# A change to a kernel

A Trainium2 kernel in raw Bass. Each change is traced through the code before it is run; then its result is given, and at the end why.

## The inputs

From the reference program:

~~~python
kernel_name = 'mk_adaln_ffn_d1_seqx_r2_1dd338'
~~~

The reference program's inputs, by name, type and shape:

~~~text
x: float32 [4, 1024, 512]
cond_512: float32 [4, 256]
L0_cond_W: float32 [1536, 512]
L0_cond_b: float32 [512]
L0_ffn_w1: float32 [2048, 512]
L0_ffn_b1: float32 [2048]
L0_ffn_w2: float32 [512, 2048]
L0_ffn_b2: float32 [512]
~~~

## The kernel

This version passes the check below. Parts that the changes do not touch are left out, as marked.

~~~python
from contextlib import ExitStack
import concourse.bass as bass
from concourse import mybir
ALU = mybir.AluOpType
ACT = mybir.ActivationFunctionType
AX = mybir.AxisListType
F32 = mybir.dt.float32
F32R = mybir.dt.float32r
BF16 = mybir.dt.bfloat16
I32 = mybir.dt.int32
I16 = mybir.dt.int16
I8 = mybir.dt.int8
U8 = mybir.dt.uint8
P = 128
TB = 512
EPS = 1e-8
LOWEST = -3.0e38
INT_EDGE = 2.0 ** 31
BANKS = 8
CONDB_AT, B1_AT = 64, 128
def adaln_quantized_ffn(nc, x, cond, cond_w, cond_b, w1, b1, w2, b2, out):
    B, S, D = x.shape
    C = cond.shape[1]
    F = w1.shape[0]
    T = B * S
    NB = T // TB
    KD = D // P
    FT = F // P
    TJ = TB // P
    KC = 2 * KD
    CK = C // P
    Q = P // 4
    SLOTS = NB // 2
    EARLY = NB - 2
    FQ = FT // 4
    WC = 4 * D
    HALF = TB // 2
    HB = FT * TB
    assert S == 2 * TB and D == TB and F == WC and NB == 2 * B == 2 * KD and NB % 4 == 0
    R = 32
    CG = P // R
    TQ = TB // R
    assert CG == KD
# ... lines 44 to 47 left out
    cw_rows = cond_w.rearrange("(k p) o -> p k o", p=P)
    w1_chunks = w1.rearrange("(c j p) d -> c p j d", p=P, j=4)
    w2_chunks = w2.rearrange("(c p) f -> c p f", p=P)
    s2_row = nc.dram_tensor("s2_row", [D], F32, kind="Internal").ap()
    spill = nc.dram_tensor("hidden_spill", [SLOTS, P, HB], F32, kind="Internal").ap()
    with ExitStack() as ctx:
        def sb(name, shape, dt=F32, stack=ctx):
            return stack.enter_context(nc.sbuf_tensor(name, shape, dt))
        def sem(name):
            return ctx.enter_context(nc.semaphore(name))
# ... lines 58 to 63 left out
        xsum = sb("xsum", [P, NB * KD])
        raw_max = sb("raw_max", [P, NB * KD])
        bias1 = sb("bias1", [P, KD, B])
        bias1_inv = sb("bias1_inv", [P, KD, B])
        top1 = sb("top1", [P, B, KD])
        col = sb("col", [P, 1])
        s_in = sb("s_in", [P, 1])
        s_in_inv = sb("s_in_inv", [P, 1])
        wmax = sb("wmax", [P, 2, 4])
        winv = sb("winv", [P, 2, 4])
        sw1 = sb("sw1", [P, FT])
        sw2 = sb("sw2", [P, KD])
        s1 = sb("s1", [P, FT])
        s1_inv = sb("s1_inv", [P, FT])
        qb1 = sb("qb1", [P, FT])
        qb1_t = sb("qb1_t", [P, FT])
        qb1_i = sb("qb1_i", [P, FT], I32)
        hmax = sb("hmax", [P, FT])
        htop = sb("htop", [P, FT])
        s_h = sb("s_h", [P, 1])
        s_h_inv = sb("s_h_inv", [P, 1])
        s_quant = sb("s_quant", [P, FT])
        s2_b = sb("s2_b", [P, D])
        b2_b = sb("b2_b", [P, D])
        steps = sb("steps", [P, 2, 4, TB], I16)
        w1_t = sb("w1_t", [P, FT, KD, P], BF16)
        w2_t = sb("w2_t", [P, FT, D], BF16)
        pool_r = sb("pool_r", [P, NB * 1024])
        pool_q = sb("pool_q", [P, 2 * WC])
        with ExitStack() as first:
            x_in = sb("x_in", [P, 2, TJ * D], F32, first)
            x_hi = sb("x_hi", [P, 2, KD, TB], F32R, first)
            x_lo = sb("x_lo", [P, 2, KD, TB], F32R, first)
# ... lines 97 to 102 left out
        cw_rest = pool_r[:, KD * D:3 * KD * D].rearrange("p (k o) -> p k o", k=KC)
        w_steps = pool_r[:, 3 * KD * D:3 * KD * D + WC // 4].bitcast(I8)
        w_bf = [pool_r[:, 3 * KD * D + WC // 4:3 * KD * D + WC // 4 + WC // 2].bitcast(BF16),
                pool_r[:, WC // 2:WC].bitcast(BF16)]
        rows = pool_r[:, 15 * WC // 4:4 * WC]
        cond_rows = rows[0:B, 0:C].rearrange("b (k p) -> b k p", k=CK)
        condb_rows = rows[0:KD, C:C + P]
        b1_rows = rows[0:FT, C + P:C + 2 * P]
        bias_in = rows[:, 0:(KD + CK) * Q].rearrange("p (k q) -> p k q", q=Q)
        act_q = pool_r[:, :].bitcast(BF16)
        x_res = pool_r
        w_in = pool_q[:, :].rearrange("p (b c) -> p b c", b=2)
        hid_q = [w1_t[:, :, :, :].rearrange("p f k q -> p f (k q)"),
                 pool_q[:, :].bitcast(BF16).rearrange("p (f t) -> p f t", t=TB)]
        bias_parts = steps[:, 0, 0:2, :].bitcast(F32).rearrange("p a b -> p (a b)")
        diag = steps[:, 1, 3, :].bitcast(F32)[:, 0:P]
        w_steps_late = steps[:, 0, 2:4, :].bitcast(I8).rearrange("p a t -> p (a t)")
        w_bf_late = steps[:, :, :, :].bitcast(BF16)[:, 1, :, :].rearrange("p a t -> p (a t)")
        b2_tmp = steps[:, 1, 0:2, :].bitcast(F32).rearrange("p a b -> p (a b)")
        steps_u8 = steps[:, :, :, :].bitcast(U8).rearrange("p a b t -> p (a b t)")
        bank = [ctx.enter_context(nc.psum_tensor(f"bank{i}", [P, 512], F32)) for i in range(BANKS)]
        XT = bank[0:4]
        REL = bank[4:8]
        x0_landed = [sem(f"x0_landed{j}") for j in range(TJ)]
        x_landed = [sem("x_landed0"), sem("x_landed1")]
        cw_landed = [sem(f"cw_landed{k}") for k in range(KD)]
        rest_landed = sem("rest_landed")
        rows_landed = sem("rows_landed")
        b2_landed = sem("b2_landed")
        w_landed = [sem("w_landed0"), sem("w_landed1")]
        zeroed = sem("zeroed")
        ident_ready = sem("ident_ready")
        dve_step = sem("dve_step")
        cols_turned = sem("cols_turned")
        cw_hi_ready = sem("cw_hi_ready")
        cw_lo_ready = sem("cw_lo_ready")
        x_turned = sem("x_turned")
        hi_ready = sem("hi_ready")
        lo_ready = sem("lo_ready")
        rel_done = sem("rel_done")
        rel_taken = sem("rel_taken")
        winv_ready = sem("winv_ready")
        sw_ready = sem("sw_ready")
        w_steps_ready = sem("w_steps_ready")
        w_bf_ready = sem("w_bf_ready")
        w_turned = [sem("w_turned0"), sem("w_turned1")]
        cols_taken = sem("cols_taken")
        mean_ready = sem("mean_ready")
# ... lines 151 to 157 left out
        act_steps_ready = sem("act_steps_ready")
        first_act_ready = sem("first_act_ready")
        s_h_ready = sem("s_h_ready")
        act_q_ready = sem("act_q_ready")
        s2_out = sem("s2_out")
        s2_landed = sem("s2_landed")
        h_done = sem("h_done")
        h_taken = sem("h_taken")
# ... lines 166 to 176 left out
        last_pieces = [(j, bank[TJ + j], slice(0, D)) for j in range(TJ - 1)]
        last_pieces += [(TJ - 1, bank[BANKS - 1], slice(0, D // 2)), (TJ - 1, bank[0], slice(D // 2, D))]
        block = ctx.enter_context(nc.Block())
        @block.sync
        def _(sp):
            def load_x(n, par):
                for c in range(CG):
                    sp.dma_start(x_in[c * R:(c + 1) * R, par, :].rearrange("i (q e) -> i q e", q=TQ),
                                 x_squares[n, c, :, :, :]).then_inc(x_landed[par], 16)
            def load_w(chunks, n, par):
                dst = w_in[:, par, :]
                src = chunks[bass.ds(n, 1)]
                if chunks is w1_chunks:
                    dst = dst.rearrange("p (j d) -> p j d", j=4)
                    src = src.rearrange("a p j d -> (a p) j d")
                else:
                    src = src.rearrange("a p f -> (a p) f")
                sp.dma_start(dst, src).then_inc(w_landed[par], 16)
            for j in range(TJ):
                sp.dma_start(x_in[:, 0, j * D:(j + 1) * D], x_blocks[0, :, j, :]).then_inc(x0_landed[j], 16)
            for k in range(1, KD):
                sp.dma_start(cw_in[:, k, :], cw_turned[0, :, k, :]).then_inc(cw_landed[k], 16)
            sp.dma_start(x_in[:, 1, :].rearrange("p (j d) -> p j d", d=D), x_blocks[1]).then_inc(x_landed[1], 16)
            for par in range(2):
                sp.sem_inc(spilled[par], 16)
                sp.sem_inc(reloaded[par], 16)
            def load_chunk(c):
                if c < KD:
                    load_w(w1_chunks, c, c % 2)
                else:
                    load_w(w2_chunks, c - KD, c % 2)
            def turn_w(c):
                sp.wait_ge(w_bf_ready, c + 1)
                if c < KD:
                    dst = w1_t[:, 4 * c:4 * c + 4, :, :].rearrange("p f k q -> p (f k) q")
                else:
                    dst = w2_t[:, :, (c - KD) * P:(c - KD + 1) * P]
                sp.dma_start_transpose(dst, w_bf[c % 2] if c < EARLY else w_bf_late).then_inc(w_turned[c % 2], 16)
            for c in range(2):
                sp.wait_ge(x_turned, KD * (c + 1))
                load_x(c + 2, c)
                load_chunk(c)
            for n in range(1, NB - 1):
                if n + 3 < NB:
                    sp.wait_ge(x_turned, KD * (n + 2))
                    load_x(n + 3, (n + 1) % 2)
                if n == NB - 4:
                    sp.dma_start(cw_rest[:, 0:KD, :], cw_turned[1]).then_inc(rest_landed, 16)
                    sp.dma_start(cw_rest[:, KD:KC, :], cw_rows[:, 2 * KD:3 * KD, :]).then_inc(rest_landed, 16)
                sp.wait_ge(w_steps_ready, 4 * n)
                load_chunk(n + 1)
                turn_w(n - 1)
            sp.dma_start(b2_b[:, :], b2.partition_broadcast(P)).then_inc(b2_landed, 16)
            for n in range(SLOTS):
                sp.wait_ge(spilled[n % 2], 16 + 16 * FQ * (n // 2))
                for q in range(FQ):
                    sp.wait_ge(h_taken, BANKS + FT * n + 4 * (q + 1))
                    sp.dma_start(spill[n, :, q * 4 * TB:(q + 1) * 4 * TB],
                                 hidden[:, n * HB + q * 4 * TB:n * HB + (q + 1) * 4 * TB]).then_inc(spilled[n % 2], 16)
                if n >= 2:
                    turn_w(EARLY + n - 2)
            sp.wait_ge(sw_ready, NB)
            sp.dma_start(s2_row.rearrange("(c p) -> p c", p=P), sw2[:, :], allow_slow_non_contiguous=True
                         ).then_inc(s2_out, 16)
            sp.wait_ge(s2_out, 16)
            sp.dma_start(s2_b[:, :], s2_row.partition_broadcast(P)).then_inc(s2_landed, 16)
            for i in range(SLOTS):
                sp.wait_ge(h_done, FT * (2 * i + 2))
                sp.wait_ge(xres_landed[i % 2], 16 * (i // 2))
                sp.dma_start(x_res[:, i * WC:(i + 1) * WC].rearrange("p (j d) -> p j d", d=D), x_blocks[i + SLOTS]
                             ).then_inc(xres_landed[i % 2], 16)
            for par in range(2):
                sp.wait_ge(spilled[par], 16 + 16 * FQ * SLOTS // 2)
            def reload(n, it, par):
                sp.wait_ge(reloaded[par], 16 + 16 * FQ * it)
                for q in range(FQ):
                    sp.wait_ge(hid_ready, 2 + FQ * n + q + 1)
                    sp.dma_start(
                        hidden[:, bass.ds(n * HB + q * 4 * TB, 4 * TB)],
                        spill[bass.ds(n, 1), :, q * 4 * TB:(q + 1) * 4 * TB].rearrange("a p c -> (a p) c")
                    ).then_inc(reloaded[par], 16)
            def store(n, slot, blk, par):
                sp.wait_ge(y_taken, 2 + n + 1)
                sp.dma_start(out_blocks[bass.ds(blk, 1), :, :, :].rearrange("a p j d -> (a p) j d"),
                             x_res[:, bass.ds(slot * WC, WC)].rearrange("p (j d) -> p j d", d=D)
                             ).then_inc(stored[par], 16)
            with sp.Fori(0, SLOTS // 2) as it:
                for par in range(2):
                    reload(2 * it + par, it, par)
                for par in range(2):
# ... lines 267 to 269 left out
                    sp.wait_ge(xres_landed[par], 16 * (SLOTS // 2 + it))
                    sp.dma_start(x_res[:, bass.ds(n * WC, WC)].rearrange("p (j d) -> p j d", d=D),
                                 x_blocks[bass.ds(n, 1), :, :, :].rearrange("a p j d -> (a p) j d")
                                 ).then_inc(xres_landed[par], 16)
            for n in range(SLOTS - 1):
                store(n + SLOTS, n, n, n % 2)
            n = SLOTS - 1
            for i, (j, _, cols) in enumerate(last_pieces):
                sp.wait_ge(y_taken, 2 + NB - 1 + i + 1)
                sp.dma_start(out_blocks[n, :, j, cols],
                             x_res[:, n * WC + j * D + cols.start:n * WC + j * D + cols.stop]
                             ).then_inc(stored[1], 16)
            sp.wait_ge(stored[0], 16 * SLOTS)
            sp.wait_ge(stored[1], 16 * (SLOTS - 1 + len(last_pieces)))
        @block.gpsimd
        def _(pool):
            pool.memset(ident[:, :], 0.0).then_inc(zeroed, 1)
            pool.memset(ident_bf[:, :], 0.0).then_inc(zeroed, 1)
            pool.wait_ge(zeroed, 2)
            for m in (ident, ident_bf):
                pool.affine_select(out=m[:, :], in_=m[:, :], compare_op=ALU.not_equal, fill=1.0, base=0,
                                   pattern=[[-1, P]], channel_multiplier=1).then_inc(ident_ready, 1)
            for n in range(2, NB):
                for k in range(KD):
                    pool.wait_ge(hi_ready, KD * n + k + 1)
                    pool.tensor_tensor(x_lo[:, n % 2, k, :], x_t[:, k, :], x_hi[:, n % 2, k, :].bitcast(F32),
                                       ALU.subtract).then_inc(lo_ready, 1)
        @block.tensor
        def _(pe):
            pe.wait_ge(ident_ready, 2)
            def keep_warm(products, moving, free_bank):
                for _ in range(products):
                    pe.matmul(free_bank[:, 0:moving.shape[-1]], ident_bf[:, :], moving, start=True, stop=True)
            def turned_by_pe(n, j, k):
                return pe.transpose(XT[k][:, j * P:(j + 1) * P],
                                    x_in[:, n, j * D:(j + 1) * D].rearrange("p (r k) -> p k r", k=KD)[:, k, :],
                                    ident[:, :])
            def product(n, k, ot, w, v):
                return pe.matmul(REL[ot][:, :], w[:, k, ot * P:(ot + 1) * P], v[:, n % 2, k, :],
                                 start=(k == 0 and w is cw_hi and v is x_hi),
                                 stop=(k == KD - 1 and w is cw_lo))
            def relation(n, ot):
                pe.wait_ge(rel_taken, KD * (n - 1) + ot + 1)
                for k in range(KD):
                    if ot == 0:
                        pe.wait_ge(lo_ready, KD * n + k + 1)
                    for w, v in ((cw_hi, x_hi), (cw_hi, x_lo), (cw_lo, x_hi)):
                        mm = product(n, k, ot, w, v)
                mm.then_inc(rel_done, 1)
            keep_warm(26, ident_bf[:, :], REL[0])
            for j in range(TJ):
                pe.wait_ge(x0_landed[j], 16)
                for k in range(KD):
                    mm = turned_by_pe(0, j, k)
                    if j == TJ - 1:
                        mm.then_inc(x_turned, 1)
                keep_warm(3, ident_bf[:, :], REL[1])
            for k in range(KD - 1):
# ... lines 328 to 350 left out
            for ot in range(KD):
                product(0, k, ot, cw_hi, x_lo)
                product(0, k, ot, cw_lo, x_hi).then_inc(rel_done, 1)
                if ot == 0:
                    pe.wait_ge(x_landed[1], 16)
                    pe.wait_ge(cols_taken, 1)
                    for kk in range(KD):
                        for j in range(TJ):
                            mm = turned_by_pe(1, j, kk)
                        mm.then_inc(x_turned, 1)
            for n in range(1, NB - 1):
                for ot in range(KD):
# ... lines 363 to 382 left out
            def spread_top(count):
                pe.wait_ge(top_ready, count)
                pe.matmul(XT[0][:, 0:P], ones_col[:, 0:1].to_broadcast([P, P]), diag, start=True, stop=True
                          ).then_inc(top_spread, 1)
            warm_w1 = w1_t[:, 0, :, :].rearrange("p k q -> p (k q)")
            pe.wait_ge(rel_taken, NB * KD - 1)
            for par in range(2):
                pe.wait_ge(w_turned[par], 16 * KD // 2)
            keep_warm(4, warm_w1, bank[6])
            spread_top(1)
            keep_warm(5, warm_w1, bank[6])
            def product1(n, ft):
                pe.wait_ge(h_taken, FT * n + ft + 1)
                for k in range(KD):
                    mm = pe.matmul(bank[ft % BANKS][:, :], w1_t[:, ft, k, :],
                                   act_q[:, bass.ds(n * (KD * TB) + k * TB, TB)],
                                   start=(k == 0), stop=(k == KD - 1))
                mm.then_inc(h_done, 1)
            pe.wait_ge(h_taken, BANKS)
            for h in range(2):
                pe.wait_ge(first_act_ready, h + 1)
                for ft in range(BANKS):
                    pe.matmul(bank[ft][:, h * HALF:(h + 1) * HALF], w1_t[:, ft, 0, :],
                              act_q[:, h * HALF:(h + 1) * HALF], start=(h == 0), stop=False)
            for k in range(1, KD):
                pe.wait_ge(first_act_ready, k + 2)
                for ft in range(BANKS):
                    mm = pe.matmul(bank[ft][:, :], w1_t[:, ft, k, :], act_q[:, k * TB:(k + 1) * TB],
# ... lines 411 to 421 left out
            for par in range(2):
                pe.wait_ge(w_turned[par], 16 * NB // 2)
            keep_warm(6, w2_t[:, 0, :], bank[2])
            spread_top(2)
            keep_warm(5, w2_t[:, 0, :], bank[2])
            pe.sem_inc(y_done, 1)
            def product2(n, par, tiles, first=False):
                for ft in range(FT):
                    if first and 0 < ft < 4:
                        pe.wait_ge(first_hid_ready, ft + 2)
                    elif not (first and ft == 0) and ft % 4 == 0:
                        pe.wait_ge(hid_ready, 2 + FQ * n + ft // 4 + 1)
                    for j in tiles:
                        if first and ft == 0 and j % 2 == 0:
                            pe.wait_ge(first_hid_ready, j // 2 + 1)
                        mm = pe.matmul(bank[TJ * par + j][:, :], hid_q[par][:, ft, j * P:(j + 1) * P],
                                       w2_t[:, ft, :], start=(ft == 0), stop=(ft == FT - 1))
                mm.then_inc(y_done, 1)
# ... lines 440 to 448 left out
            pe.wait_ge(y_taken, NB - 1 + 1)
            for i, (j, y_bank, cols) in enumerate(last_pieces):
                if i == TJ:
                    pe.wait_ge(y_taken, NB + 1)
                for ft in range(FT):
                    if i == 0 and ft % 4 == 0:
                        pe.wait_ge(hid_ready, 2 + FQ * (NB - 1) + ft // 4 + 1)
                    mm = pe.matmul(y_bank[:, cols], hid_q[1][:, ft, j * P:(j + 1) * P], w2_t[:, ft, cols],
                                   start=(ft == 0), stop=(ft == FT - 1))
                mm.then_inc(y_done, 1)
        @block.scalar
        def _(act):
            def take_hi(n, k):
                act.wait_ge(x_turned, KD * n + k + 1)
                act.activation(x_hi[:, n % 2, k, :], XT[k][:, :] if n < 2 else x_t[:, k, :],
                               ACT.Copy, accum_out=xsum[:, n * KD + k:n * KD + k + 1]).then_inc(hi_ready, 1)
            def quantize_w(c):
                early = c < EARLY
                as_int, as_bf = (w_steps, w_bf[c % 2]) if early else (w_steps_late, w_bf_late)
                act.wait_ge(winv_ready, c + 1)
                act.wait_ge(w_bf_ready, c)
                for j in range(4):
                    t = 0 if c >= KD else j
                    act.activation(as_int[:, j * D:(j + 1) * D], w_in[:, c % 2, j * D:(j + 1) * D], ACT.Copy,
                                   scale=winv[:, c % 2, t:t + 1]).then_inc(w_steps_ready, 1)
                act.wait_ge(w_steps_ready, 4 * (c + 1))
                if early and c >= 2:
                    act.wait_ge(w_turned[c % 2], 16 * (c // 2))
                elif c > EARLY:
                    act.wait_ge(w_turned[EARLY % 2], 16 * NB // 2)
                act.activation(as_bf, as_int, ACT.Copy).then_inc(w_bf_ready, 1)
            act.sem_inc(act_q_ready, 2)
            act.sem_inc(act_steps_ready, SLOTS + 1)
            act.dma_start(cw_in[:, 0, :], cw_turned[0, :, 0, :]).then_inc(cw_landed[0], 16)
            act.dma_start(cond_rows, cond.rearrange("b (k p) -> b k p", p=P)).then_inc(rows_landed, 16)
            act.dma_start(condb_rows, cond_b.rearrange("(k p) -> k p", p=P)).then_inc(rows_landed, 16)
            act.dma_start(b1_rows, b1.rearrange("(k p) -> k p", p=P)).then_inc(rows_landed, 16)
            for k in range(KD):
                act.wait_ge(cw_landed[k], 16)
                act.activation(cw_hi[:, k, :], cw_in[:, k, :], ACT.Copy).then_inc(cw_hi_ready, 1)
                take_hi(0, k)
            for n in range(NB - 1):
                for k in range(KD):
                    take_hi(n + 1, k)
                if n > 0:
                    quantize_w(n - 1)
            act.wait_ge(last_peaked, 1)
            act.activation(raw[:, (NB * KD - 1) * TB:NB * KD * TB], REL[KD - 1][:, :], ACT.Copy).then_inc(last_taken, 1)
            act.wait_ge(last_taken, 1)
            act.wait_ge(s_in_ready, 1)
            for par in range(2):
                act.wait_ge(w_turned[par], 16 * EARLY // 2)
            act_steps = steps_u8[:, 0:KD * TB]
            def quantize_act(n):
                act.wait_ge(act_q_ready, 1 + n)
                for k in range(KD):
                    ins = act.activation(act_steps[:, k * TB:(k + 1) * TB],
                                         raw[:, (n * KD + k) * TB:(n * KD + k + 1) * TB], ACT.Identity,
                                         scale=s_in_inv[:, 0:1], bias=bias1_inv[:, k, n // 2:n // 2 + 1])
                ins.then_inc(act_steps_ready, 1)
                act.wait_ge(act_steps_ready, SLOTS + 1 + n + 1)
                act.activation(act_q[:, n * KD * TB:(n + 1) * KD * TB], act_steps, ACT.Copy
                               ).then_inc(act_q_ready, 1)
            for n in range(1, NB):
                quantize_act(n)
            act.wait_ge(first_act_ready, KD + 1)
            for c in range(EARLY, NB):
                quantize_w(c)
            def quantize_hidden(n, slot, q):
                act.wait_ge(hid_ready, FQ * n + q + 1)
                for f in range(4):
                    ft = 4 * q + f
                    ins = act.activation(steps[:, q % 2, f, :], hidden[:, bass.ds(slot * HB + ft * TB, TB)],
                                         ACT.Copy, scale=s_quant[:, ft:ft + 1])
                ins.then_inc(steps_ready, 1)
            act.wait_ge(s_h_ready, 1)
            act.activation(s_quant[:, :], s1[:, :], ACT.Copy, scale=s_h_inv[:, 0:1]).then_inc(s_quant_ready, 1)
            act.wait_ge(s_quant_ready, 1)
            act.sem_inc(steps_ready, 1)
            for q in range(1, FQ):
                quantize_hidden(0, 0, q)
            for q in range(FQ):
                quantize_hidden(1, 1, q)
            with act.Fori(2, SLOTS) as slot:
                for q in range(FQ):
                    quantize_hidden(slot, slot, q)
            with act.Fori(0, SLOTS // 2) as it:
                for par in range(2):
                    slot = 2 * it + par
                    act.wait_ge(reloaded[par], 16 + 16 * FQ * (it + 1))
                    for q in range(FQ):
                        quantize_hidden(SLOTS + slot, slot, q)
        @block.vector
        def _(dve):
            done = [0]
            def step(ins):
                done[0] += 1
                ins.then_inc(dve_step, 1)
                dve.wait_ge(dve_step, done[0])
            def mark(ins):
                done[0] += 1
                ins.then_inc(dve_step, 1)
                return done[0]
            def take_lo(n, k):
                dve.wait_ge(hi_ready, KD * n + k + 1)
                dve.tensor_tensor(x_lo[:, n, k, :], XT[k][:, :], x_hi[:, n, k, :].bitcast(F32),
                                  ALU.subtract).then_inc(lo_ready, 1)
            def turn_x(n):
                dve.wait_ge(x_landed[n % 2], 16 * (CG * (n // 2) + n % 2))
                dve.wait_ge(rel_done, KD * (n - 1))
                squares = x_in[:, n % 2, :].rearrange("p (q r k) -> p k q r", q=TQ, k=KD)
                for k in range(KD):
                    if n > 2:
                        dve.wait_ge(lo_ready, KD * (n - 1) + k + 1)
                    dve.transpose(x_t[:, k, :].rearrange("p (q i) -> p q i", i=R),
                                  squares[:, k, :, :]).then_inc(x_turned, 1)
            def take_relation(n, ot):
                dve.wait_ge(rel_done, KD * n + ot + 1)
                dve.tensor_scalar(raw[:, (n * KD + ot) * TB:(n * KD + ot + 1) * TB], REL[ot][:, :], 1.0, None,
                                  ALU.mult, ALU.max, accum_out=raw_max[:, n * KD + ot:n * KD + ot + 1]
                                  ).then_inc(rel_taken, 1)
            def scale_w(n):
                w2_rows = n >= KD
                cols = 1 if w2_rows else 4
                par = n % 2
                dve.wait_ge(w_landed[par], 16 * (n // 2 + 1))
                step(dve.tensor_reduce(wmax[:, par, 0:cols], w_in[:, par, :].rearrange("p (j d) -> p j d", j=cols),
                                       AX.X, ALU.max, apply_absolute_value=True))
                step(dve.tensor_scalar(wmax[:, par, 0:cols], wmax[:, par, 0:cols], EPS, 1.0 / 127.0,
                                       ALU.max, ALU.mult))
                dve.tensor_copy(sw2[:, n - KD:n - KD + 1] if w2_rows else sw1[:, 4 * n:4 * n + 4],
                                wmax[:, par, 0:cols]).then_inc(sw_ready, 1)
                dve.reciprocal(winv[:, par, 0:cols], wmax[:, par, 0:cols]).then_inc(winv_ready, 1)
            step(dve.memset(ones_col[:, :], 1.0))
            step(dve.memset(hmax[:, :], LOWEST))
            step(dve.memset(raw_max[:, :], LOWEST))
            for k in range(KD):
                dve.wait_ge(cw_landed[k], 16)
                dve.wait_ge(cw_hi_ready, k + 1)
                dve.tensor_tensor(cw_lo[:, k, :], cw_in[:, k, :], cw_hi[:, k, :].bitcast(F32), ALU.subtract
                                  ).then_inc(cw_lo_ready, 1)
                take_lo(0, k)
# ... lines 591 to 604 left out
            for n in range(1, NB - 1):
                turn_x(n + 1)
                take_relation(n, 0)
                if n == NB - 2:
# ... lines 609 to 612 left out
                    dve.wait_ge(mean_ready, 1)
                    dve.tensor_scalar(bias_in[:, 0:KD, 0:B], bias_in[:, 0:KD, 0:B], 1.0 / S, None, ALU.mult
                                      ).then_inc(mean_ready, 1)
                scale_w(n - 1)
                for ot in range(1, KD - 1):
                    take_relation(n, ot)
                take_relation(n, KD - 1)
            by_batch = raw_max[:, :].rearrange("p (b h k) -> p h b k", h=2, k=KD)
            n = NB - 1
            dve.wait_ge(bias_done, 1)
            dve.tensor_copy(bias_parts, XT[0][:, :]).then_inc(parts_ready, 1)
            take_relation(n, 0)
            take_relation(n, 1)
            dve.wait_ge(bias_done, 2)
            for k in range(KD):
                ins = dve.tensor_scalar(bias1[:, k, :], XT[3][:, k * B:(k + 1) * B],
                                        condb_col[:, k:k + 1], None, ALU.add)
            step(ins)
            take_relation(n, 2)
            dve.wait_ge(rel_taken, NB * KD - 1)
            step(dve.tensor_tensor(top1[:, :, :], by_batch[:, 0], by_batch[:, 1], ALU.max))
            step(dve.tensor_tensor(top1[:, :, :], top1[:, :, :],
                                   bias1[:, :, :].rearrange("p k b -> p b k"), ALU.add))
            step(dve.tensor_reduce(col[:, :], top1[:, :, :], AX.XY, ALU.max))
            def scale_of(count, scale, inverse):
                dve.tensor_scalar(diag, ident[:, :], col[:, 0:1], None, ALU.mult).then_inc(top_ready, 1)
                dve.wait_ge(top_spread, count)
                all_tops = XT[0][:, 0:P]
                step(dve.tensor_scalar(all_tops, all_tops, 1.0 / 255.0, EPS / 255.0, ALU.mult, ALU.max,
                                       accum_out=scale[:, :]))
                step(dve.reciprocal(inverse[:, :], scale[:, :]))
            dve.wait_ge(rel_done, NB * KD)
            dve.tensor_scalar(bias_parts, REL[KD - 1][:, :], bias1[:, KD - 1, B - 1:B], col[:, 0:1],
                              ALU.add, ALU.max, accum_out=col[:, :]).then_inc(last_peaked, 1)
            dve.wait_ge(last_peaked, 1)
            scale_of(1, s_in, s_in_inv)
            for i, (k, cols) in enumerate([(0, slice(0, HALF)), (0, slice(HALF, TB))]
                                          + [(k, slice(0, TB)) for k in range(1, KD)]):
                at = slice(k * TB + cols.start, k * TB + cols.stop)
                step(dve.tensor_scalar(steps[:, 1, k, cols], raw[:, at], bias1[:, k, 0:1],
                                       s_in_inv[:, 0:1], ALU.add, ALU.mult))
                dve.tensor_scalar(act_q[:, at], steps[:, 1, k, cols], 0.0, 255.0,
                                  ALU.max, ALU.min).then_inc(first_act_ready, 1)
                if i == 0:
                    dve.wait_ge(last_taken, 1)
# ... lines 658 to 661 left out
            dve.sem_inc(act_steps_ready, 1)
            def rounded(value, as_int, kept):
                step(dve.tensor_copy(as_int, value))
                step(dve.tensor_scalar(kept, value, -INT_EDGE, INT_EDGE, ALU.max, ALU.min))
                step(dve.tensor_tensor(value, value, kept, ALU.subtract))
                step(dve.tensor_tensor(value, value, as_int, ALU.add))
            step(dve.tensor_scalar(s1[:, :], sw1[:, :], s_in[:, 0:1], None, ALU.mult))
            step(dve.reciprocal(s1_inv[:, :], s1[:, :]))
            step(dve.tensor_tensor(qb1[:, :], b1_col[:, :], s1_inv[:, :], ALU.mult))
            rounded(qb1[:, :], qb1_i[:, :], qb1_t[:, :])
            def take_h(n, slot, spill_wait):
                if spill_wait is None:
                    dve.wait_ge(act_steps_ready, 1 + SLOTS * slot)
                else:
                    dve.wait_ge(*spill_wait)
                dve.wait_ge(h_taken, BANKS + FT * n)
                for ft in range(FT):
                    dve.wait_ge(h_done, FT * n + ft + 1)
                    dve.tensor_scalar(hidden[:, bass.ds(slot * HB + ft * TB, TB)], bank[ft % BANKS][:, :],
                                      qb1[:, ft:ft + 1], hmax[:, ft:ft + 1], ALU.add, ALU.max,
                                      accum_out=hmax[:, ft:ft + 1]).then_inc(h_taken, 1)
            for slot in range(SLOTS):
                take_h(slot, slot, None)
                if slot % 2 == 0:
                    scale_w(EARLY + slot // 2)
            for slot in range(SLOTS):
                if slot == 1:
                    dve.wait_ge(b2_landed, 16)
                    dve.wait_ge(s2_landed, 16)
                    for par in range(2):
                        dve.wait_ge(w_turned[par], 16 * NB // 2)
                    step(dve.reciprocal(b2_tmp, s2_b[:, :]))
                    step(dve.tensor_tensor(b2_b[:, :], b2_b[:, :], b2_tmp, ALU.mult))
                take_h(SLOTS + slot, slot, (spilled[slot % 2], 16 + 16 * FQ * (slot // 2 + 1)))
            dve.wait_ge(h_taken, BANKS + FT * NB)
            step(dve.tensor_tensor(htop[:, :], hmax[:, :], s1[:, :], ALU.mult))
            step(dve.tensor_reduce(col[:, :], htop[:, :], AX.X, ALU.max))
            scale_of(2, s_h, s_h_inv)
            dve.sem_inc(s_h_ready, 1)
            dve.sem_inc(hid_ready, 2)
            def cast_hidden(n, q, par):
                dve.wait_ge(steps_ready, FQ * n + q + 1)
                if q == 0:
                    dve.wait_ge(y_done, n)
                dve.tensor_scalar(hid_q[par][:, 4 * q:4 * q + 4, :], steps[:, q % 2, :, :], 0.0, 255.0,
                                  ALU.max, ALU.min).then_inc(hid_ready, 1)
            last_x = (SLOTS - 1) * WC
            def finish_last():
                for i, (j, y_bank, cols) in enumerate(last_pieces):
                    y, xs = y_bank[:, cols], x_res[:, last_x + j * D + cols.start:last_x + j * D + cols.stop]
                    dve.wait_ge(y_done, NB - 1 + 2 + i)
                    step(dve.tensor_tensor(y, y, s2_b[:, cols], ALU.mult))
                    dve.tensor_tensor(xs, xs, y, ALU.add).then_inc(y_taken, 1)
            def finish(n, par, slot, landed, casts=()):
                xs = [x_res[:, bass.ds(slot * WC + j * D, D)] for j in range(TJ)]
                ys = [bank[TJ * par + j][:, :] for j in range(TJ)]
                dve.wait_ge(xres_landed[par], landed)
                for j in range(TJ):
                    dve.tensor_tensor(xs[j], xs[j], b2_b[:, :], ALU.add).then_inc(sums_ready, 1)
                dve.wait_ge(y_done, n + 2)
                for j in range(TJ):
                    dve.tensor_tensor(ys[j], ys[j], s2_b[:, :], ALU.mult).then_inc(sums_ready, 1)
                for q in casts:
                    cast_hidden(n + 2, q, par)
# ... lines 726 to 729 left out
            dve.sem_inc(y_taken, 1)
            for f, cols in [(0, slice(0, HALF)), (0, slice(HALF, TB))] + [(f, slice(0, TB)) for f in range(1, 4)]:
                step(dve.tensor_scalar(steps[:, 0, f, cols], hidden[:, f * TB + cols.start:f * TB + cols.stop],
                                       s1[:, f:f + 1], s_h_inv[:, 0:1], ALU.mult, ALU.mult))
                dve.tensor_scalar(hid_q[0][:, f, cols], steps[:, 0, f, cols], 0.0, 255.0, ALU.max, ALU.min
                                  ).then_inc(first_hid_ready, 1)
            dve.wait_ge(first_hid_ready, 5)
            dve.sem_inc(hid_ready, 1)
            cast_hidden(0, 1, 0)
            step(dve.tensor_scalar(s2_b[:, :], s2_b[:, :], s_h[:, 0:1], None, ALU.mult))
            step(dve.tensor_scalar(b2_b[:, :], b2_b[:, :], s_h_inv[:, 0:1], None, ALU.mult))
            cast_hidden(0, 2, 0)
# ... lines 742 to 766 left out
_INS = ['x', 'cond_512', 'L0_cond_W', 'L0_cond_b', 'L0_ffn_w1', 'L0_ffn_b1', 'L0_ffn_w2', 'L0_ffn_b2']
def kernel(**inputs):
# ... lines 769 to 774 left out
    for name in _INS:
        a = _np.ascontiguousarray(inputs[name])
        arrays[f"in_{name}_dram"] = a
        args.append(nc.dram_tensor(f"in_{name}_dram", a.shape, _mybir.dt.from_np(a.dtype), kind="ExternalInput").ap())
    shape = inputs['x'].shape
    args.append(nc.dram_tensor("out_dram", shape, _mybir.dt.float32, kind="ExternalOutput").ap())
# ... lines 781 to 784 left out
~~~

## The check

Each version is built for the chip and then run in the instruction-level simulator with its race detector on. The run must end, and the outputs must be finite and agree with the reference within bounds. A version can fail by a data race, a semaphore race, a deadlock, NaN or inf, wrong values, a read of memory that it has not written, or a refusal by the build. The simulator fills memory that was never written with NaN and refuses most reads of bytes that still belong to an earlier tile.

## Change 1, to the kernel above

~~~diff
--- before.py
+++ after.py
@@ -31,7 +31,6 @@
     CK = C // P
     Q = P // 4
     SLOTS = NB // 2
-    EARLY = NB - 2
     FQ = FT // 4
     WC = 4 * D
     HALF = TB // 2
@@ -70,7 +69,7 @@
         s_in = sb("s_in", [P, 1])
         s_in_inv = sb("s_in_inv", [P, 1])
         wmax = sb("wmax", [P, 2, 4])
-        winv = sb("winv", [P, 2, 4])
+        winv = sb("winv", [P, 3, 4])
         sw1 = sb("sw1", [P, FT])
         sw2 = sb("sw2", [P, KD])
         s1 = sb("s1", [P, FT])
@@ -116,9 +115,9 @@
                  pool_q[:, :].bitcast(BF16).rearrange("p (f t) -> p f t", t=TB)]
         bias_parts = steps[:, 0, 0:2, :].bitcast(F32).rearrange("p a b -> p (a b)")
         diag = steps[:, 1, 3, :].bitcast(F32)[:, 0:P]
-        w_steps_late = steps[:, 0, 2:4, :].bitcast(I8).rearrange("p a t -> p (a t)")
-        w_bf_late = steps[:, :, :, :].bitcast(BF16)[:, 1, :, :].rearrange("p a t -> p (a t)")
-        b2_tmp = steps[:, 1, 0:2, :].bitcast(F32).rearrange("p a b -> p (a b)")
+        w_rows = [w_in[:, c % 2, :] for c in range(NB - 1)] + [x_in[:, 0, :]]
+        w_bfs = [w_bf[c % 2] for c in range(NB - 1)] + [x_in[:, 1, WC // 2:WC].bitcast(BF16)]
+        b2_tmp = steps[:, 0, 2:4, :].bitcast(F32).rearrange("p a b -> p (a b)")
         steps_u8 = steps[:, :, :, :].bitcast(U8).rearrange("p a b t -> p (a b t)")
         bank = [ctx.enter_context(nc.psum_tensor(f"bank{i}", [P, 512], F32)) for i in range(BANKS)]
         XT = bank[0:4]
@@ -130,6 +129,7 @@
         rows_landed = sem("rows_landed")
         b2_landed = sem("b2_landed")
         w_landed = [sem("w_landed0"), sem("w_landed1")]
+        last_w_landed = sem("last_w_landed")
         zeroed = sem("zeroed")
         ident_ready = sem("ident_ready")
         dve_step = sem("dve_step")
@@ -183,15 +183,12 @@
                 for c in range(CG):
                     sp.dma_start(x_in[c * R:(c + 1) * R, par, :].rearrange("i (q e) -> i q e", q=TQ),
                                  x_squares[n, c, :, :, :]).then_inc(x_landed[par], 16)
-            def load_w(chunks, n, par):
-                dst = w_in[:, par, :]
-                src = chunks[bass.ds(n, 1)]
-                if chunks is w1_chunks:
-                    dst = dst.rearrange("p (j d) -> p j d", j=4)
-                    src = src.rearrange("a p j d -> (a p) j d")
+            def load_chunk(c):
+                landed = w_landed[c % 2] if c < NB - 1 else last_w_landed
+                if c < KD:
+                    sp.dma_start(w_rows[c].rearrange("p (j d) -> p j d", j=4), w1_chunks[c]).then_inc(landed, 16)
                 else:
-                    src = src.rearrange("a p f -> (a p) f")
-                sp.dma_start(dst, src).then_inc(w_landed[par], 16)
+                    sp.dma_start(w_rows[c], w2_chunks[c - KD]).then_inc(landed, 16)
             for j in range(TJ):
                 sp.dma_start(x_in[:, 0, j * D:(j + 1) * D], x_blocks[0, :, j, :]).then_inc(x0_landed[j], 16)
             for k in range(1, KD):
@@ -200,18 +197,13 @@
             for par in range(2):
                 sp.sem_inc(spilled[par], 16)
                 sp.sem_inc(reloaded[par], 16)
-            def load_chunk(c):
-                if c < KD:
-                    load_w(w1_chunks, c, c % 2)
-                else:
-                    load_w(w2_chunks, c - KD, c % 2)
             def turn_w(c):
                 sp.wait_ge(w_bf_ready, c + 1)
                 if c < KD:
                     dst = w1_t[:, 4 * c:4 * c + 4, :, :].rearrange("p f k q -> p (f k) q")
                 else:
                     dst = w2_t[:, :, (c - KD) * P:(c - KD + 1) * P]
-                sp.dma_start_transpose(dst, w_bf[c % 2] if c < EARLY else w_bf_late).then_inc(w_turned[c % 2], 16)
+                sp.dma_start_transpose(dst, w_bfs[c]).then_inc(w_turned[c % 2], 16)
             for c in range(2):
                 sp.wait_ge(x_turned, KD * (c + 1))
                 load_x(c + 2, c)
@@ -223,23 +215,28 @@
                 if n == NB - 4:
                     sp.dma_start(cw_rest[:, 0:KD, :], cw_turned[1]).then_inc(rest_landed, 16)
                     sp.dma_start(cw_rest[:, KD:KC, :], cw_rows[:, 2 * KD:3 * KD, :]).then_inc(rest_landed, 16)
-                sp.wait_ge(w_steps_ready, 4 * n)
-                load_chunk(n + 1)
+                if n == NB - 3:
+                    sp.wait_ge(x_turned, KD * (n + 2))
+                    load_chunk(NB - 1)
+                if n < NB - 2:
+                    sp.wait_ge(w_steps_ready, 4 * n)
+                    load_chunk(n + 1)
                 turn_w(n - 1)
             sp.dma_start(b2_b[:, :], b2.partition_broadcast(P)).then_inc(b2_landed, 16)
+            turn_w(NB - 2)
+            sp.wait_ge(sw_ready, NB)
+            sp.dma_start(s2_row.rearrange("(c p) -> p c", p=P), sw2[:, :], allow_slow_non_contiguous=True
+                         ).then_inc(s2_out, 16)
+            sp.wait_ge(w_turned[1], 16 * (NB // 2 - 1))
+            turn_w(NB - 1)
+            sp.wait_ge(s2_out, 16)
+            sp.dma_start(s2_b[:, :], s2_row.partition_broadcast(P)).then_inc(s2_landed, 16)
             for n in range(SLOTS):
                 sp.wait_ge(spilled[n % 2], 16 + 16 * FQ * (n // 2))
                 for q in range(FQ):
                     sp.wait_ge(h_taken, BANKS + FT * n + 4 * (q + 1))
                     sp.dma_start(spill[n, :, q * 4 * TB:(q + 1) * 4 * TB],
                                  hidden[:, n * HB + q * 4 * TB:n * HB + (q + 1) * 4 * TB]).then_inc(spilled[n % 2], 16)
-                if n >= 2:
-                    turn_w(EARLY + n - 2)
-            sp.wait_ge(sw_ready, NB)
-            sp.dma_start(s2_row.rearrange("(c p) -> p c", p=P), sw2[:, :], allow_slow_non_contiguous=True
-                         ).then_inc(s2_out, 16)
-            sp.wait_ge(s2_out, 16)
-            sp.dma_start(s2_b[:, :], s2_row.partition_broadcast(P)).then_inc(s2_landed, 16)
             for i in range(SLOTS):
                 sp.wait_ge(h_done, FT * (2 * i + 2))
                 sp.wait_ge(xres_landed[i % 2], 16 * (i // 2))
@@ -462,21 +459,20 @@
                 act.wait_ge(x_turned, KD * n + k + 1)
                 act.activation(x_hi[:, n % 2, k, :], XT[k][:, :] if n < 2 else x_t[:, k, :],
                                ACT.Copy, accum_out=xsum[:, n * KD + k:n * KD + k + 1]).then_inc(hi_ready, 1)
-            def quantize_w(c):
-                early = c < EARLY
-                as_int, as_bf = (w_steps, w_bf[c % 2]) if early else (w_steps_late, w_bf_late)
+            def round_w(c):
                 act.wait_ge(winv_ready, c + 1)
                 act.wait_ge(w_bf_ready, c)
                 for j in range(4):
                     t = 0 if c >= KD else j
-                    act.activation(as_int[:, j * D:(j + 1) * D], w_in[:, c % 2, j * D:(j + 1) * D], ACT.Copy,
-                                   scale=winv[:, c % 2, t:t + 1]).then_inc(w_steps_ready, 1)
+                    act.activation(w_steps[:, j * D:(j + 1) * D], w_rows[c][:, j * D:(j + 1) * D], ACT.Copy,
+                                   scale=winv[:, c % 2 + c // (NB - 1), t:t + 1]).then_inc(w_steps_ready, 1)
+            def cast_w(c):
                 act.wait_ge(w_steps_ready, 4 * (c + 1))
-                if early and c >= 2:
+                if c == NB - 1:
+                    act.wait_ge(x_turned, KD * NB)
+                elif c >= 2:
                     act.wait_ge(w_turned[c % 2], 16 * (c // 2))
-                elif c > EARLY:
-                    act.wait_ge(w_turned[EARLY % 2], 16 * NB // 2)
-                act.activation(as_bf, as_int, ACT.Copy).then_inc(w_bf_ready, 1)
+                act.activation(w_bfs[c], w_steps, ACT.Copy).then_inc(w_bf_ready, 1)
             act.sem_inc(act_q_ready, 2)
             act.sem_inc(act_steps_ready, SLOTS + 1)
             act.dma_start(cw_in[:, 0, :], cw_turned[0, :, 0, :]).then_inc(cw_landed[0], 16)
@@ -491,13 +487,18 @@
                 for k in range(KD):
                     take_hi(n + 1, k)
                 if n > 0:
-                    quantize_w(n - 1)
+                    round_w(n - 1)
+                    cast_w(n - 1)
+            round_w(NB - 2)
+            cast_w(NB - 2)
+            round_w(NB - 1)
             act.wait_ge(last_peaked, 1)
             act.activation(raw[:, (NB * KD - 1) * TB:NB * KD * TB], REL[KD - 1][:, :], ACT.Copy).then_inc(last_taken, 1)
             act.wait_ge(last_taken, 1)
+            cast_w(NB - 1)
             act.wait_ge(s_in_ready, 1)
             for par in range(2):
-                act.wait_ge(w_turned[par], 16 * EARLY // 2)
+                act.wait_ge(w_turned[par], 16 * (NB // 2 - 1))
             act_steps = steps_u8[:, 0:KD * TB]
             def quantize_act(n):
                 act.wait_ge(act_q_ready, 1 + n)
@@ -507,13 +508,12 @@
                                          scale=s_in_inv[:, 0:1], bias=bias1_inv[:, k, n // 2:n // 2 + 1])
                 ins.then_inc(act_steps_ready, 1)
                 act.wait_ge(act_steps_ready, SLOTS + 1 + n + 1)
+                if n == NB - 2:
+                    act.wait_ge(w_turned[0], 16 * NB // 2)
                 act.activation(act_q[:, n * KD * TB:(n + 1) * KD * TB], act_steps, ACT.Copy
                                ).then_inc(act_q_ready, 1)
             for n in range(1, NB):
                 quantize_act(n)
-            act.wait_ge(first_act_ready, KD + 1)
-            for c in range(EARLY, NB):
-                quantize_w(c)
             def quantize_hidden(n, slot, q):
                 act.wait_ge(hid_ready, FQ * n + q + 1)
                 for f in range(4):
@@ -571,14 +571,17 @@
                 w2_rows = n >= KD
                 cols = 1 if w2_rows else 4
                 par = n % 2
-                dve.wait_ge(w_landed[par], 16 * (n // 2 + 1))
-                step(dve.tensor_reduce(wmax[:, par, 0:cols], w_in[:, par, :].rearrange("p (j d) -> p j d", j=cols),
+                if n == NB - 1:
+                    dve.wait_ge(last_w_landed, 16)
+                else:
+                    dve.wait_ge(w_landed[par], 16 * (n // 2 + 1))
+                step(dve.tensor_reduce(wmax[:, par, 0:cols], w_rows[n].rearrange("p (j d) -> p j d", j=cols),
                                        AX.X, ALU.max, apply_absolute_value=True))
                 step(dve.tensor_scalar(wmax[:, par, 0:cols], wmax[:, par, 0:cols], EPS, 1.0 / 127.0,
                                        ALU.max, ALU.mult))
                 dve.tensor_copy(sw2[:, n - KD:n - KD + 1] if w2_rows else sw1[:, 4 * n:4 * n + 4],
                                 wmax[:, par, 0:cols]).then_inc(sw_ready, 1)
-                dve.reciprocal(winv[:, par, 0:cols], wmax[:, par, 0:cols]).then_inc(winv_ready, 1)
+                dve.reciprocal(winv[:, par + n // (NB - 1), 0:cols], wmax[:, par, 0:cols]).then_inc(winv_ready, 1)
             step(dve.memset(ones_col[:, :], 1.0))
             step(dve.memset(hmax[:, :], LOWEST))
             step(dve.memset(raw_max[:, :], LOWEST))
@@ -619,9 +622,11 @@
                 take_relation(n, KD - 1)
             by_batch = raw_max[:, :].rearrange("p (b h k) -> p h b k", h=2, k=KD)
             n = NB - 1
+            scale_w(NB - 2)
             dve.wait_ge(bias_done, 1)
             dve.tensor_copy(bias_parts, XT[0][:, :]).then_inc(parts_ready, 1)
             take_relation(n, 0)
+            scale_w(NB - 1)
             take_relation(n, 1)
             dve.wait_ge(bias_done, 2)
             for k in range(KD):
@@ -676,23 +681,24 @@
                     dve.wait_ge(*spill_wait)
                 dve.wait_ge(h_taken, BANKS + FT * n)
                 for ft in range(FT):
+                    if n == 0 and ft == FT // 4:
+                        dve.wait_ge(w_turned[1], 16 * NB // 2)
                     dve.wait_ge(h_done, FT * n + ft + 1)
                     dve.tensor_scalar(hidden[:, bass.ds(slot * HB + ft * TB, TB)], bank[ft % BANKS][:, :],
                                       qb1[:, ft:ft + 1], hmax[:, ft:ft + 1], ALU.add, ALU.max,
                                       accum_out=hmax[:, ft:ft + 1]).then_inc(h_taken, 1)
             for slot in range(SLOTS):
                 take_h(slot, slot, None)
-                if slot % 2 == 0:
-                    scale_w(EARLY + slot // 2)
             for slot in range(SLOTS):
                 if slot == 1:
                     dve.wait_ge(b2_landed, 16)
                     dve.wait_ge(s2_landed, 16)
-                    for par in range(2):
-                        dve.wait_ge(w_turned[par], 16 * NB // 2)
+                    dve.wait_ge(w_bf_ready, NB)
                     step(dve.reciprocal(b2_tmp, s2_b[:, :]))
                     step(dve.tensor_tensor(b2_b[:, :], b2_b[:, :], b2_tmp, ALU.mult))
                 take_h(SLOTS + slot, slot, (spilled[slot % 2], 16 + 16 * FQ * (slot // 2 + 1)))
+            for par in range(2):
+                dve.wait_ge(w_turned[par], 16 * NB // 2)
             dve.wait_ge(h_taken, BANKS + FT * NB)
             step(dve.tensor_tensor(htop[:, :], hmax[:, :], s1[:, :], ALU.mult))
             step(dve.tensor_reduce(col[:, :], htop[:, :], AX.X, ALU.max))
~~~

### Trace

1. Hunks in order.
   - `EARLY` goes; `winv` grows from [P,2,4] to [P,3,4].
   - `w_rows` and `w_bfs` put chunk 7's rows in `x_in[:, 0, :]` and its bf16 steps in `x_in[:, 1, 1024:2048]`. `b2_tmp` moves to `steps[:, 0, 2:4]`. New semaphore `last_w_landed`.
   - SP: `load_chunk` is rewritten. Chunk 7 loads at n=5. `turn_w(6)`, the s2 row and `turn_w(7)` now precede the spills.
   - ACT: `quantize_w` splits into `round_w` and `cast_w`; chunks 6 and 7 are done before `quantize_act`, which gains a `w_turned[0]` wait at n=6.
   - DVE: `scale_w(6)` and `scale_w(7)` move to the final block. `take_h` gains a wait at ft 4, and the waits around `b2_tmp` change.

2. Numbers. D=TB=512, KD=4, NB=8, SLOTS=4, FT=16, FQ=4, WC=2048. In `pool_r` (floats): `cw_rest` 2048..6144, `w_steps` 6144..6656, `w_bf[0]` 6656..7680, `w_bf[1]` 1024..2048, `rows` 7680..8192. act_q block n covers 1024n..1024(n+1).

3. Is `x_in[:, 0]` free when chunk 7 lands? Loads into parity 0 are blocks 0, 2, 4, 6 (block 6 at n=3). SP at n=5 runs `sp.wait_ge(x_turned, KD * (n + 2))` = 28, so blocks 0 to 6 are turned. Blocks from 2 on are read from `x_t` by ACT and Pool, so the last reader of the raw half is `turn_x(6)`. Closed.

4. Can that wait stall? `turn_x(6)` is at DVE n=5. Ahead of it is `scale_w(3)`, whose chunk is loaded at SP n=2. Later `scale_w(4)` needs chunk 4, loaded at SP n=3. SP then waits w_steps_ready 20, from `round_w(4)` in ACT's n=5, after `take_hi(6)`. No cycle.

5. Is `x_in[:, 1]` free for `cast_w(7)`? Block 7 landed there and `turn_x(7)` reads it; `act.wait_ge(x_turned, KD * NB)` = 32 covers all four pieces. The slice has 1024 floats = 2048 bf16, the size of `w_steps`.

6. Landing counts. `w_landed[0]` takes chunks 0, 2, 4, 6 = 64, and `scale_w(6)` waits 16*4=64. `w_landed[1]` takes 1, 3, 5 = 48, and `scale_w(5)` waits 48. Chunk 7 has its own semaphore at 16. Chunk 6 is loaded after w_steps_ready 20, so chunk 4 has been rounded; its reduction came before winv_ready 5.

7. Does a `winv` column get overwritten early? `scale_w(6)` writes column 0 after chunk 6 landed, hence after `round_w(4)`. Chunk 7's load is not tied to `round_w(5)`, but 1 + 7//7 = 2 picks column 2 on both engines, first written by DVE and read behind winv_ready 8. `wmax` belongs to DVE alone, and the writes its reads depend on go through `step`.

8. `w_steps` reuse. `round_w(7)` waits w_bf_ready 7, after `cast_w(6)`. `cast_w(7)` waits w_steps_ready 32. Only the last raw copy lies between, and it writes elsewhere.

9. bf16 buffers and `w_turned`. `cast_w(6)` waits w_turned[0] 48 (turns 0, 2, 4), so buffer 0 is free. `cast_w(7)` has no w_turned wait, so could turn 7's increments mix with turn 5's? SP runs `sp.wait_ge(w_turned[1], 16 * (NB // 2 - 1))` = 48 before `turn_w(7)`. The Trainium skill's DMA page warns of two in-flight DMAs sharing a semaphore; that wait keeps them apart. All transposes remain on SP's stream.

10. act_q overwrites. `quantize_act(1)` covers `w_bf[1]`; ACT waited 48 on both parities, so turn 5 is finished. Block 6 covers `w_steps` and half of `w_bf[0]`: `cast_w(7)` comes before the activations of `quantize_act(1)`, whose `act_steps_ready` increment ACT itself waits for, and `act.wait_ge(w_turned[0], 16 * NB // 2)` = 64 covers turn 6. Block 7 covers the other half, later in the same stream. DVE's block 0 takes 0..1024, apart from these. `x_res` loads follow h_done for those blocks.

11. Does `hidden` overwrite chunk 7? The allocation line is left out. With `x_in` first in the `first` stack, `hidden` starts at its base: ft 0..3 cover `x_in[:, 0]`, 4..5 the first half of `x_in[:, 1]`, 6..7 the bf16 chunk. The act_steps_ready thresholds (9 for slot 2, 13 for slot 3) fit `raw` in slots 2 and 3. For ft 0..3, `round_w(7)` precedes the copy that raises `last_taken`, which DVE awaits before its second first-act piece. For 6..7, DVE waits w_turned[1] = 64 at ft=4. Ordered.

12. Does that ft=4 wait deadlock? `turn_w(7)` needs w_bf_ready 8, sw_ready 8 and w_turned[1] 48. sw_ready 8 comes from `scale_w(7)` after `take_relation(7, 0)`; ACT's `cast_w(7)` needs last_peaked, reached by DVE before `take_h`. SP has no spill wait ahead of it. `scale_w(6)` needs only chunk 6. It closes without a loop.

13. `b2_tmp`. `act_steps` is the first 2048 bytes, `steps[:, 0, 0:2]`; `diag` is in [1,3]; first-act pieces are in [1,*]. [0,2:4] is 2048 bytes = 512 floats and has no user between the removed late chunks and the first hidden tiles, which DVE itself writes later. If `x_t` aliases `steps`, its readers ended with rel_done 32. The dropped `first_act_ready` wait guarded only the late buffers.

14. `s2_b` arrives earlier. It has its own `sb` allocation; `sw2` is complete at sw_ready 8, and s2_out orders the DRAM round trip. DVE waits `s2_landed` before its reciprocal.

15. Space. Large tensors: steps 8192 + w1_t 16384 + w2_t 16384 + pool_r 32768 + pool_q 16384 + s2_b and b2_b 4096 = 94208. An inferred `hidden` of 131072 makes 225280 of 229376 bytes. Printed small tensors are near 1.1 KB, identities and columns under 1 KB more; `winv` adds 16 bytes. About 2 KB should remain, though the left-out lines prevent an exact total.

16. Legality. Chunk 7's transpose source is 2-byte, 128 partitions, 12288 bytes past `x_in`'s base, a multiple of 32. `w1_chunks[c]` is [p,j,d] against a matching view; `w2_chunks[c - KD]` is [P,2048]. No shown line still uses `EARLY`.

17. Weighing. No fault follows from the printed lines. The riskiest new access is DVE's hidden write over the bf16 chunk in `x_in[:, 1]`, closed by `dve.wait_ge(w_turned[1], 16 * NB // 2)` at ft 4. What remains uncertain is aliasing in left-out lines. The forecast is a pass.

Verdict before the run: it passes the check (chance of passing: 84 in 100).

### Result

The version passed the check.

## Why change 1 passed

A near version failed with a data race:

~~~text
RaceCondition: Single-core race (core 0)
WRITE(winv) without proper synchronization with prior op READ(winv) which is Activation instruction #69, but this WRITE is only synchronized with Activation instructions through #65.
Prior Instruction I-2010 : ACT Activation out=[dt.int8@pool_r_set+26112:[[32768, 128], [1, 512]]] in=[dt.float32@pool_q_set+3584:[[4096, 128], [1, 512]], 0, dt.float32@winv_set+4:[[8, 128], [1, 1]], 0] func=ActivationFunctionType.Copy  update:S[w_steps_ready]++1
Current Instruction I-2757 : DVE Reciprocal out=[dt.float32@winv_set+4:[[8, 128], [1, 1]]] in=[dt.float32@wmax_set+4:[[8, 128], [1, 1]]]  update:S[winv_ready]++1
~~~

From that version to this one:

~~~diff
--- before.py
+++ after.py
@@ -70,5 +70,5 @@
         s_in_inv = sb("s_in_inv", [P, 1])
         wmax = sb("wmax", [P, 2, 4])
-        winv = sb("winv", [P, 2, 4])
+        winv = sb("winv", [P, 3, 4])
         sw1 = sb("sw1", [P, FT])
         sw2 = sb("sw2", [P, KD])
@@ -466,5 +466,5 @@
                     t = 0 if c >= KD else j
                     act.activation(w_steps[:, j * D:(j + 1) * D], w_rows[c][:, j * D:(j + 1) * D], ACT.Copy,
-                                   scale=winv[:, c % 2, t:t + 1]).then_inc(w_steps_ready, 1)
+                                   scale=winv[:, c % 2 + c // (NB - 1), t:t + 1]).then_inc(w_steps_ready, 1)
             def cast_w(c):
                 act.wait_ge(w_steps_ready, 4 * (c + 1))
@@ -582,5 +582,5 @@
                 dve.tensor_copy(sw2[:, n - KD:n - KD + 1] if w2_rows else sw1[:, 4 * n:4 * n + 4],
                                 wmax[:, par, 0:cols]).then_inc(sw_ready, 1)
-                dve.reciprocal(winv[:, par, 0:cols], wmax[:, par, 0:cols]).then_inc(winv_ready, 1)
+                dve.reciprocal(winv[:, par + n // (NB - 1), 0:cols], wmax[:, par, 0:cols]).then_inc(winv_ready, 1)
             step(dve.memset(ones_col[:, :], 1.0))
             step(dve.memset(hmax[:, :], LOWEST))
~~~

The easiest place to break was the `winv` column for chunk 7. Chunk 6 is loaded only after `sp.wait_ge(w_steps_ready, 4 * n)` at n=5, value 20, so `round_w(4)` has finished with column 0 before `scale_w(6)` writes it. Chunk 7 goes into `x_in[:, 0, :]`. The wait just ahead of its load is for `x_turned` 28, SP's earlier waits reach only `w_steps_ready` 16, and `scale_w(NB - 1)` itself waits only for `last_w_landed`. Nothing there orders DVE after `round_w(5)`.

The near version let chunks 5 and 7 both use column 1. In its message the ACT read at `pool_q_set+3584` with `winv_set+4` matches `round_w(5)`, j=3. The DVE `Reciprocal` writes one element at `winv_set+4`, so it is `scale_w(5)` or `scale_w(7)`; `round_w(5)` waits for the first through `winv_ready` 6, so the later write is `scale_w(7)`. DVE was ordered only through Activation #65, four before #69. That is likely the last `take_hi` of block 7, reached through `take_relation(n, 0)`.

Now `winv[:, c % 2 + c // (NB - 1), t:t + 1]` and the matching reciprocal give chunk 7 column 2, so that write and that read no longer share bytes. `round_w(7)` still waits for `winv_ready` 8. The deciding rule, an overwrite by another engine must be ordered after the earlier read, comes from the message. The missing order comes from the code.

The trace in hindsight. The forecast was right. Step 7 decided it: it saw that chunk 7's load "is not tied to `round_w(5)`" and named column 2, which is the near version's fault and its cure. Step 17 ranked the hidden write over the bf16 chunk as riskier; that is a separate place, and no run without its wait is shown. Step 11 rests on left-out lines for the place of `hidden` and `raw`, step 13 for `x_t`. Step 15's 225280 bytes rests on a guessed `hidden` size and on 229376 bytes, without the descriptor scratch that the Trainium skill subtracts. The result settles that the build accepts the space and that the simulator finds no race or deadlock. Behaviour on a chip: not run.

To carry over. When a double-buffered item moves to a landing buffer and semaphore of its own, check every small side buffer it still indexes by parity, here `winv`: the old load wait may have been what ordered its reuse.
